# A change to a kernel

A Trainium2 kernel in raw Bass. Each change is traced through the code before it is run; then its result is given, and at the end why.

## The inputs

From the reference program:

~~~python
kernel_name = 'mk_seq_postln_d1_jaxref_r4_5dff55'
~~~

The reference program's inputs, by name, type and shape:

~~~text
L0_attn_x: float32 [4, 1024, 256]
L0_attn_in_proj_w: float32 [768, 256]
L0_attn_in_proj_b: float32 [768]
L0_attn_out_proj_w: float32 [256, 256]
L0_attn_out_proj_b: float32 [256]
L0_ffn_router_weight: float32 [16, 256]
L0_ffn_e_bias: float32 [16]
L0_ffn_gate_w: float32 [16, 128, 256]
L0_ffn_up_w: float32 [16, 128, 256]
L0_ffn_down_w: float32 [16, 256, 128]
L0_ffn_sh_gate_w: float32 [256, 256]
L0_ffn_sh_up_w: float32 [256, 256]
L0_ffn_sh_down_w: float32 [256, 256]
~~~

## The kernel

This version passes the check below. Parts that the changes do not touch are left out, as marked.

~~~python
import concourse.bass as bass
from concourse import mybir
from contextlib import ExitStack
from collections import defaultdict
F32 = mybir.dt.float32
F16 = mybir.dt.float16
I32 = mybir.dt.int32
U32 = mybir.dt.uint32
ALU = mybir.AluOpType
ACT = mybir.ActivationFunctionType
AX = mybir.AxisListType
P = 128
B, S, D = 4, 1024, 256
T = B * S
H, HD = 16, 16
WIN = 64
NE, I, NSH, TOPK = 16, 128, 2, 4
NX = NE + NSH
EPS = 1e-5
CH = 512
NC = T // CH
NT = CH // P
KD = D // P
NH2 = S // CH
BT = S // P
WSC = 64.0
BIG = 32768.0
HG = 4
NG = H // HG
NR = B * NG
VW = HG * (HD + 1)
MR = 112
SLOTS = [(qc, kt, max(qc * CH, kt * P - WIN)) for qc in range(NH2) for kt in range(S // P)
         if kt * P - WIN < (qc + 1) * CH]
NSL = len(SLOTS)
NST = NSL * HG
HALF = [max(i for i, sl in enumerate(SLOTS) if sl[0] == qc) for qc in range(NH2)]
MASKED = [i for i, (_, kt, q0) in enumerate(SLOTS) if kt * P + WIN > q0]
# ... lines 39 to 44 stand in the diff
NPB = [a + b for a, b in zip(NPS, NPR)]
UNITS_B = max(UNITS_OF)
# ... lines 47 to 49 left out
TILES_TO, ROUTED_TO, SHARED_TO = (before_group(a) for a in ([n for _, _, n in GROUPS], NPR, [n // 2 for n in NPS]))
REGS = 8
WCOL = 6 * D
NRES = 3
NGR = len(GROUPS)
# ... lines 55 to 60 left out
        for piece, (lo, hi) in enumerate([(0, min(w, CH)), (CH, w)]):
# ... lines 62 to 65 left out
UNITS = max_units()
NU = len(UNITS)
NEEDS = [0, next(u for u, (t, _, _, hi, _) in enumerate(UNITS) if t * P >= CH or hi > CH)]
SECOND = next(u for u, (t, *_) in enumerate(UNITS) if t * P >= CH)
TAIL = 4
FIXED = 256
def share(slot):
    cols = [(qc + 1) * CH - q0 + FIXED for qc, _, q0 in SLOTS]
    lo, hi = (NU * sum(cols[:n]) // sum(cols) for n in (slot, slot + 1))
    return [((n - TAIL) % NU, n >= TAIL) for n in range(lo, hi)]
# ... lines 76 to 81 stand in the diff
    pe = {}
    act, dve, pool, sp = (defaultdict(list) for _ in range(4))
    def put(job, h):
        while h in pe:
            h += 1
        pe[h] = job
        return h
    for G in range(NR):
        s0 = 2 * NSL * G
        for (g, half, at) in ((G, 1, s0 + 3), (G + 1, 0, s0 + 2 * FIRST + 1)):
            if g < NR:
# ... lines 93 to 95 left out
        for qc, at in ((0, s0 + 2 * (HALF[0] + 3) + 1), (1, s0 + 2 * NSL + 5 if G < NR - 1 else s0 + 2 * NSL + 1)):
            pe[at] = ("outT", G, qc)
            dve[at + 1].append(("normal", G, qc))
        if G + 2 < NR:
# ... lines 100 to 114 stand in the diff
            o = put(("ont", c, k), o + 1)
            act[o].append(("oh", c, k))
            dve[o + 1].append(("ol", c, k))
        y = o + 1 + gap
        for j in range(2):
            y = put(("yo", c, j), y + 1)
# ... lines 121 to 123 left out
        pool[y + 4].append(("rstd", c))
        act[y + 5].append(("norm", c))
# ... lines 126 to 135 stand in the diff
    ready, routed = {}, {}
    for g, (b, j0, tiles_) in enumerate(GROUPS):
        late = b == B - 1
        for c in sorted({chunk_of(g, t) for t in range(tiles_)}):
            e = span * (b + 1) + ((3 if late else 6) if c % NH2 else -9)
            sp[e - 1 if not late else tail - 14].append(("load_res", c))
            pool[e + 4 if not late else tail - 10].append(("add_bo", c))
            ready[c], at = chain(c, e, 0 if c == NC - 2 else 1)
# ... lines 144 to 146 left out
        q = put(("pos", g), at + gap * RPARTS + 2)
        for n in range(PPARTS):
# ... lines 149 to 163 stand in the diff
        order[g, n] = len(order)
        q = put(("gu", g, n), max([h, q + 1] + [y + 1 for y in second[1 - NHB:2 - NHB]]))
        gu_at.append(q)
        act[q].append(("tanh", g, n))
        dve[q + 1].append(("gate", g, n))
# ... lines 169 to 175 stand in the diff
            sp[y + 3].append(("store_y", g, n))
        elif n % NSH:
            y = put(("ysh", g, n), q + (5 if q < tail else 7))
# ... lines 179 to 181 left out
    for g in range(NGR):
        at = max(last[g] + 6, w)
        if g == B - 2:
# ... lines 185 to 192 stand in the diff
                c = chunk_of(g, t)
                dve[w + 2].append(("aggr2", c))
                pool[w + 3].append(("rstd2", c))
                act[w + 4].append(("norm2", c))
# ... lines 197 to 207 stand in the diff
    def __init__(self, eng):
        self.eng, self.known = eng, {}
    def wait_ge(self, sem, value):
        if value > self.known.get(id(sem), 0):
            self.eng.wait_ge(sem, value)
            self.known[id(sem)] = value
def attention_moe(nc, x, xT, winT, bqkT, bvr, woutT, bout, rwT, ebias, gwT, uwT, dwT, sgT, suT, sdT, out):
    with ExitStack() as ctx:
        q_dram = nc.dram_tensor("q_dram", [NH2, 2, B * D // 2, 2, CH], F16).ap()
        k_dram = nc.dram_tensor("k_dram", [NH2, 2, B * D // 2, 2, CH], F16).ap()
# ... lines 218 to 223 stand in the diff
                return where.enter_context(nc.sbuf_tensor(prefix + name, shape, dt))
            return sb
        att = attention_memory(opener(ctx, "a_"))
# ... lines 227 to 233 stand in the diff
    QS = [sb(f"QS{p}", [P, NH2, HG, CH], F16) for p in range(2)]
    KS = [sb(f"KS{p}", [P, NH2, HG // 2, CH], F16) for p in range(2)]
    VG = [sb(f"VG{p}", [P, BT, VW], F32) for p in range(2)]
    idb = sb("idb", [P, P], F16)
    tri = sb("tri", [P, P], F16)
    mx = sb("mx", [P, 2, NH2, HG, NT], F32)
    mT = [sb(f"mT{half}", [HG * NT, P], F16) for half in range(NH2)]
# ... lines 241 to 246 left out
    PT = [sb(f"PT{p}", [P, HG, CH], F32) for p in range(2)]
    O = sb("O", [P, NH2, NT, D], F32)
    W = sb("W", [P, NX, WCOL], F16)
    wo = zero.rearrange("p (k d) -> p k d", k=KD)
    woh = sb("woh", [P, KD, D], F16)
    wol = sb("wol", [P, KD, D], F16)
    rwf = sb("rwf", [P, KD, NE], F32)
    rwh = sb("rwh", [P, KD, NE], F16)
    rwl = sb("rwl", [P, KD, NE], F16)
    bo = sb("bo", [P, D], F32)
    eb = sb("eb", [P, NE], F32)
    mhalf = sb("mhalf", [P, NT], F32)
    lower = sb("lower", [P, NE, NE], F32)
    before = sb("before", [P, P], F16)
# ... lines 261 to 267 left out
def projection_memory(sb):
# ... lines 269 to 275 left out
    xh = [sb(f"xh{p}", [P, KD, CH], F16) for p in range(2)]
    xl = [sb(f"xl{p}", [P, KD, CH], F16) for p in range(2)]
    qkf = [sb(f"qkf{m}", [P, CH], F32) for m in range(4)]
    qk16 = [sb(f"qk16{p}", [P, 2, 4, CH], F16) for p in range(2)]
    vs = [sb(f"vs{p}", [P, NG, NT, HG * HD], F32) for p in range(2)]
    return xf, xh, xl, qkf, qk16, stage, winh, winl, bqk, bqs, bv, vs
def expert_memory(sb):
# ... lines 283 to 290 stand in the diff
    th = sb("th", [P, BT, NE], F32)
    sc = sb("sc", [P, BT, NE], F32)
    two = [sb(f"two{i}", [P, BT * 4, 2], F32) for i in range(2)]
    gs = sb("gs", [P, BT, 4], F32)
    gg = [sb(f"gg{i}", [P, BT, 4, 4], F32) for i in range(2)]
    rk = sb("rk", [P, BT, 4], F32)
    m8 = sb("m8", [P, BT, 8], F32)
    i8 = sb("i8", [P, BT, 8], U32)
    is_k = sb("is_k", [P, BT, TOPK, NE], F32)
    pick = sb("pick", [P, BT, TOPK, NE], F32)
    wk = [sb(f"wk{i}", [P, BT, TOPK], F32) for i in range(3)]
    tot = sb("tot", [P, BT], F32)
    full = sb("full", [P, NE, BT], F32)
# ... lines 304 to 312 left out
    slot = [sb(f"slot{i}", [P, BT, TOPK], U32) for i in range(3)]
    xt = [sb(f"xt{i}", [P, 4, 2 * P], F16) for i in range(3)]
    tq = [sb(f"tq{i}", [P, 2 * P], F32) for i in range(2)]
    ga = [sb(f"ga{i}", [P, 2 * P], F32) for i in range(2)]
    hf = [sb(f"hf{i}", [P, 2 * P], F32) for i in range(NHF)]
# ... lines 318 to 333 stand in the diff
    x_loaded = [pre["x_loaded0"], pre["x_loaded1"]]
    qk_written = [pre["qk_written0"], pre["qk_written1"]]
    v_written = [pre["v_written0"], pre["v_written1"]]
    s = sems("""zeroed stack_zero tri_done stack_const otb_zero v_ones stacked00 stacked01 stacked10 stacked11
# ... lines 338 to 349 stand in the diff
    raw_loaded = [s["raw_loaded0"], s["raw_loaded1"]]
    res_loaded = [f["res_loaded0"], f["res_loaded1"]]
    gathered = [f["gathered0"], f["gathered1"]]
    scattered = [f["scattered0"], f["scattered1"]]
# ... lines 354 to 361 stand in the diff
        j = i - LATE
        return late_tiles[j % NXL], xt_late[j % NXL], j // NXL * 16 + 16, i - NXL if j >= NXL else -1
    NM = 6
    EARLY = NU - TAIL
    SPREAD = [(c, m) for c in range(4, NC) for m in range(NM)]
    FIRST_S = {at: range(EARLY * n // len(SPREAD), EARLY * (n + 1) // len(SPREAD)) for n, at in enumerate(SPREAD)}
    BOTH_AT = next(at for at in SPREAD if FIRST_S[at].stop > SECOND)
# ... lines 369 to 375 stand in the diff
    def nth(g, n):
        return ORDER[g, n]
    def routed_nth(g, n):
        return ROUTED_TO[g] + n - NPS[g]
    def shared_nth(g, n):
        return SHARED_TO[g] + n // NSH
    def free_h(q):
        g, n = PAIRS[q]
        if n < NPS[g]:
            return f["ysh_ready"], shared_nth(g, n) + 1
        return f["y_ready"], routed_nth(g, n) + 1
    def last_shared(c):
        return max(nth(g, n) for g in range(NGR) for n in range(NPS[g]) if shared_place(g, n)[0] == c)
# ... lines 389 to 392 left out
    def residual_of(g, t, n):
        b, j0, _ = GROUPS[g]
        return R[b % NRES][:, j0 + t:j0 + t + n, :]
    def emptied(job):
# ... lines 397 to 399 left out
        if kind == "ST":
            return s["exp_done"], a[0] * NST + a[1] * HG + a[2] + 1
        if kind == "proj":
# ... lines 403 to 407 left out
        if kind == "ont":
            return f["ol_done"], a[0] * KD + a[1] + 1
# ... lines 410 to 416 stand in the diff
            return f["pos_copied"], a[0] + 1
# ... lines 418 to 421 left out
        if kind == "ysh":
# ... lines 423 to 428 stand in the diff
        @block.tensor
        def _(pe):
            on = Waits(pe)
            def take(ring, *job):
                at = RINGS[ring][turn[ring] % len(RINGS[ring])]
# ... lines 434 to 439 left out
            def scores(G, u):
                p, k = G % 2, G // 2
                t, piece, lo, hi, heads = UNITS[u]
# ... lines 443 to 454 left out
                mm.then_inc(s["s_ready"], 1)
            def scoresT(G, i, h):
# ... lines 457 to 461 left out
                pe.matmul(ps[:, 0:(qc + 1) * CH - q0],
                          KS[p][0:MR + 1, kt // NT, h % 2, kt % NT * P:kt % NT * P + P],
                          QS[p][0:MR + 1, qc, h, q0 - qc * CH:CH], start=True, stop=True).then_inc(s["st_ready"], 1)
            def weighted(G, i):
# ... lines 466 to 474 left out
                else:
                    on.wait_ge(s["exp_done"], G * NST + (i + 1) * HG)
# ... lines 477 to 486 left out
            def outT(ring, G, qc):
# ... lines 488 to 490 left out
                    mm = pe.transpose(ps[:, j * P:j * P + P], OTs[:, j * P:j * P + P], ident[:])
# ... lines 492 to 503 stand in the diff
                                if m < 4:
                                    mm = pe.matmul(ps[:], w[:, kk, m * P:m * P + P], xx[:, kk, :],
                                                   start=(n == 0), stop=(n == 5))
                                else:
                                    lo = (2 * (m - 4) + half) * P
                                    mm = pe.matmul(ps[:, half * D:half * D + D], xx[:, kk, lo:lo + P],
                                                   w[:, kk, 2 * D:3 * D], start=(n == 0), stop=(n == 5))
                                n += 1
                    mm.then_inc(pre["proj_ready"], 1)
                    for u in FIRST_S.get((c, m), ()):
                        scores(0, u)
                    if (c, m) == MAX_AT:
                        maxT("project", 0, 0)
            experts = {}
            def load_experts(b, n):
                on.wait_ge(f["unit_done"], b + 1)
                _, regs = nc.values_load_multi_w_load_instructions(
# ... lines 521 to 528 left out
            def fill(h):
# ... lines 530 to 545 left out
                elif what == "yo":
                    c, i = a
                    on.wait_ge(f["ol_done"], c * KD + KD)
# ... lines 549 to 557 left out
                    mm.then_inc(f["yo_ready"], 1)
                elif what == "x1t":
                    c, k = a
                    on.wait_ge(f["x1_done"], c * NT + NT)
                    ps = take(ring, "x1t", c, k)
                    for j in range(NT):
                        mm = pe.transpose(ps[:, j * P:j * P + P], x1_of(c)[:, j, k * P:k * P + P], ident[:])
# ... lines 565 to 571 stand in the diff
                        for o, w in ((x1h, rwh), (x1l, rwh), (x1h, rwl)):
                            for k in range(KD):
# ... lines 574 to 576 left out
                    mm.then_inc(f["lg_ready"], 1)
# ... lines 578 to 588 left out
                elif what == "gu":
                    b, n = a
# ... lines 591 to 597 stand in the diff
                    else:
                        i = routed_nth(b, n)
                        u = 2 * (n - NPS[b])
                        if u % REGS == 0:
                            load_experts(b, u)
                        tile, loaded, value, _ = rows_in(i)
# ... lines 604 to 618 left out
                    mm.then_inc(f["gu_ready"], 1)
# ... lines 620 to 630 left out
                elif what == "ysh":
# ... lines 632 to 635 left out
                    for v in range(2):
                        for z in range(NSH):
                            r = nth(b, n - NSH + 1 + z) % NHB
                            for i, (o, at) in enumerate(((hh, 4 * D), (hh, 5 * D), (hl, 4 * D))):
                                mm = pe.matmul(ps[:, v * D:v * D + D], o[r][:, v * P:v * P + P],
# ... lines 641 to 649 stand in the diff
            for G in range(NR):
                round_of[0] = G
                def some_scores(units):
                    for u, ahead in units:
                        if not ahead:
                            scores(G, u)
                        elif G + 1 < NR:
                            scores(G + 1, u)
# ... lines 658 to 675 left out
        def _(sp):
# ... lines 677 to 681 left out
            for k in range(KD):
                sp.dma_start(stage[:, k, :], winT.rearrange("(k p) n -> p k n", p=P)[:, k])\
                  .then_inc(pre[f"w_loaded{k}"], 16)
            sp.dma_start(bqk[:], bqkT).then_inc(pre["b_loaded"], 16)
# ... lines 686 to 688 left out
            def project(c):
                p = c % 2
                on.wait_ge(pre["qk_lo"], c * 4 + 4)
                for m in range(4):
                    at = c // 2 * (D // 2) + (m % 2) * HD * HG
                    dst = (q_dram, k_dram)[m // 2][p, :, at:at + HD * HG].rearrange("s d i t -> (d i) s t")
                    sp.dma_start(dst, qk16[p][:, :, m, :]).then_inc(qk_written[p], 16)
                on.wait_ge(pre["v_done"], c * NT + NT)
                sp.dma_start(v_dram[c // 2][:, :, p * NT:p * NT + NT, :], vs[p][:]).then_inc(v_written[p], 16)
# ... lines 698 to 709 left out
            def load_v(G):
                sp.dma_start(VG[G % 2][:, :, 0:HG * HD], v_dram[G // NG][:, G % NG]).then_inc(v_loaded[G % 2], 16)
# ... lines 712 to 715 left out
            def load_raw(n):
# ... lines 717 to 720 left out
                if n < NSH:
                    gs, us = (a.rearrange("(k p) (e i) -> k p e i", p=P, i=I)[:, :, n, :] for a in (sgT, suT))
                    src = sdT.rearrange("(e i) n -> e i n", i=I)[n]
                else:
                    gs, us = (a[:, n - NSH, :].rearrange("(k p) i -> k p i", p=P) for a in (gwT, uwT))
                    src = dwT[:, n - NSH, :]
                for kk in range(KD):
                    sp.dma_start(g[:, kk, :], gs[kk]).then_inc(raw_loaded[p], 16)
                    sp.dma_start(u[:, kk, :], us[kk]).then_inc(raw_loaded[p], 16)
                sp.dma_start(d, src).then_inc(raw_loaded[p], 16)
            def fill(h):
                for what, *a in SP_AT.get(h, ()):
                    if what == "put_max":
                        put_max(*a)
                    elif what == "stack":
                        G, half = a
                        on.wait_ge(s["st_ready"], (G - 2) * NST + (NST if half else FIRST * HG))
                        stack(G, half)
                    elif what == "load_v":
                        on.wait_ge(s["pv_done"], (a[0] - 1) * NSL)
# ... lines 741 to 743 left out
                    elif what == "fill_rows":
                        on.wait_ge(f["zero_done"], 1)
                        n, i = a[0] // 2, a[0] % 2
                        to = rows[i][n * 2 * P:n * 2 * P + 2 * P, :].rearrange("(p r) d -> p (r d)", p=P)
                        sp.dma_start(to, zero.bitcast(F16)).then_inc(f["rows_zero"], 16)
                    elif what == "load_res":
                        c, = a
# ... lines 751 to 756 stand in the diff
                        at = (n - NPS[b]) * 2 * P
                        on.wait_ge(*rows_of(b))
                        tile, loaded, _, past_user = rows_in(i)
# ... lines 760 to 765 stand in the diff
                        b, n = a
                        i = routed_nth(b, n)
                        at = (n - NPS[b]) * 2 * P
                        on.wait_ge(f["y_out"], i + 1)
                        sp.dma_start(outs[b % 2][at:at + 2 * P, :].rearrange("(v p) d -> p v d", p=P), ys[i % 3][:])\
# ... lines 771 to 776 left out
            project(0)
            project(1)
            for p in range(2):
# ... lines 780 to 791 stand in the diff
            sp.wait_ge(s["v_ones"], 2)
            load_v(0)
# ... lines 794 to 800 stand in the diff
                project(c)
            for p in range(2):
                sp.wait_ge(qk_written[p], 64 * (NC // 2))
                sp.wait_ge(v_written[p], 16 * (NC // 2))
            for h in range(END):
                fill(h)
            sp.wait_ge(f["out_written"], 16 * NC)
        @block.gpsimd
        def _(pool):
            on = Waits(pool)
            pool.memset(idb[:], 0.0).then_inc(s["zeroed"], 1)
            pool.memset(tri[:], 0.0).then_inc(s["zeroed"], 1)
            pool.wait_ge(s["zeroed"], 2)
            pool.affine_select(out=idb[:], in_=idb[:], compare_op=ALU.not_equal, fill=BIG, base=0,
                               pattern=[[-1, P]], channel_multiplier=1).then_inc(s["tri_done"], 1)
            pool.affine_select(out=tri[:], in_=tri[:], compare_op=ALU.is_ge, fill=-BIG, base=0,
                               pattern=[[-1, P]], channel_multiplier=1).then_inc(s["tri_done"], 1)
# ... lines 818 to 825 left out
            def split_x(c):
                p = c % 2
                on.wait_ge(pre["x_hi"], c + 1)
                pool.tensor_tensor(xl[p][:], xf[p][:], xh[p][:], op=ALU.subtract).then_inc(pre["x_split"], 1)
# ... lines 830 to 851 left out
            pool.wait_ge(f["w_loaded"], 64)
            def mask(G, i):
                qc, kt, q0 = SLOTS[i]
                w = min((qc + 1) * CH, kt * P + WIN) - q0
                for h in range(0, HG, 2):
                    on.wait_ge(s["exp_done"], G * NST + i * HG + h + 2)
# ... lines 858 to 860 left out
            def rstd_(w, c, var, eps, neg, power, done):
                on.wait_ge(var, c * NT + NT)
                pool.tensor_scalar(ve[w][:], mv[w][:, :, 1], EPS, None, op0=ALU.add).then_inc(eps, 1)
                pool.tensor_scalar(nm[w][:], mv[w][:, :, 0], -1.0, None, op0=ALU.mult).then_inc(neg, 1)
                on.wait_ge(eps, c + 1)
                pool.tensor_tensor(rstd[w][:], ve[w][:], mhalf[:], op=ALU.pow).then_inc(power, 1)
                on.wait_ge(neg, c + 1)
                on.wait_ge(power, c + 1)
                pool.tensor_tensor(nm[w][:], nm[w][:], rstd[w][:], op=ALU.mult).then_inc(done, 1)
            def fill(h):
                for what, *a in POOL_AT.get(h, ()):
# ... lines 872 to 877 left out
                    elif what == "rstd":
                        on.wait_ge(f["x1_done"], a[0] * NT)
# ... lines 880 to 884 left out
                    elif what == "row_lo":
                        c, = a
                        j = c % NH2 * NT
                        on.wait_ge(f["row_hi"], c + 1)
                        pool.tensor_tensor(XR[:, j:j + NT, D:2 * D], x1_of(c), XR[:, j:j + NT, 0:D], op=ALU.subtract)\
                            .then_inc(f["row_lo"], 1)
                    elif what == "scatter":
                        b, t, k = a
                        on.wait_ge(f["slot_done"], b + 1)
                        on.wait_ge(f["row_lo"], chunk_of(b, GROUPS[b][2] - 1) + 1)
                        on.wait_ge(f["rows_zero"], UNITS_B * 16)
                        if b >= 2:
                            on.wait_ge(f["gu_ready"], nth(b - 2, NPB[b - 2] - 1) + 1)
                        at = GROUPS[b][1] + t
                        pool.indirect_dma_start(rows[b % 2], bass.IndirectOffsetOnAxis(ap=slot[b % 3][:, at, k:k + 1],
                                                axis=0), XR[:, at, :], None).then_inc(scattered[b % 2], 16)
# ... lines 901 to 916 left out
        def _(act):
            on = Waits(act)
            def load_x(c, p):
                on.wait_ge(pre["x_split"], c - 1)
                act.dma_start(xf[p][:], xT[:, c * CH:c * CH + CH].rearrange("(k p) t -> p k t", p=P))\
                   .then_inc(x_loaded[p], 16)
            def hi_x(c):
# ... lines 924 to 926 left out
                act.copy(xh[p][:], xf[p][:]).then_inc(pre["x_hi"], 1)
            hi_x(0)
            for k in range(KD):
                act.wait_ge(pre[f"w_loaded{k}"], 16)
# ... lines 931 to 953 left out
            def exp(G, i, h):
                qc, kt, q0 = SLOTS[i]
                on.wait_ge(s["st_ready"], G * NST + i * HG + h + 1)
                if h == 0:
                    on.wait_ge(s["pv_done"], G * NSL + i - 1)
# ... lines 959 to 961 left out
            def out_copy(G, qc):
                on.wait_ge(s["pv_done"], G * NSL + HALF[qc] + 1)
                on.wait_ge(s["ott_ready"], G * NH2 + qc)
                act.copy(OTs[:], otbank[:]).then_inc(s["ot_done"], 1)
            act.wait_ge(f["w_loaded"], 64)
            act.mul(rwh[:], rwf[:], WSC).then_inc(f["rw_hi"], 1)
            act.mul(woh[:], wo[:], WSC).then_inc(f["rw_hi"], 1)
            def fill(h):
                for what, *a in ACT_AT.get(h, ()):
# ... lines 971 to 978 left out
                    elif what == "oh":
                        c, k = a
                        on.wait_ge(f["ont_ready"], c * KD + k + 1)
                        on.wait_ge(f["yo_ready"], c * 2)
                        act.copy(Oh[:, k, :], bank("ont", c, k)[:]).then_inc(f["oh_done"], 1)
                    elif what == "row_hi":
                        c, = a
                        j = c % NH2 * NT
# ... lines 987 to 997 stand in the diff
                    elif what == "th":
                        c, = a
                        j = c % NH2 * NT
                        on.wait_ge(f["lg_ready"], c + 1)
                        on.wait_ge(f["wk_done"], c // NH2)
                        act.activation(th[:, j:j + NT, :].rearrange("p j e -> p (j e)"),
                                       bank("lg", c)[:, 0:NT * NE], ACT.Tanh, scale=0.5 / WSC)\
                           .then_inc(f["th_done"], 1)
                    elif what == "norm":
                        c, = a
                        on.wait_ge(f["rstd_done"], c + 1)
                        for j in range(NT):
                            act.activation(x1_of(c)[:, j, :], x1_of(c)[:, j, :], ACT.Identity, bias=nm[0][:, j:j + 1],
                                           scale=rstd[0][:, j:j + 1]).then_inc(f["x1_done"], 1)
                    elif what == "norm2":
                        c, = a
                        on.wait_ge(f["rstd2_done"], c + 1)
                        for j in range(NT):
                            act.activation(x1_of(c)[:, j, :], x1_of(c)[:, j, :], ACT.Identity, bias=nm[1][:, j:j + 1],
                                           scale=rstd[1][:, j:j + 1]).then_inc(f["out_ready"], 1)
                    elif what == "tanh":
                        q = nth(*a)
                        on.wait_ge(f["gu_ready"], q + 1)
# ... lines 1021 to 1055 left out
        def _(dve):
# ... lines 1057 to 1067 left out
            def smax(G, u):
                t, piece, lo, hi, heads = UNITS[u]
                n, w = len(heads), hi - lo
                on.wait_ge(s["s_ready"], G * NU + u + 1)
# ... lines 1072 to 1076 left out
            def both(G, half):
                on.wait_ge(s["max_done"], G * NU + (NU if half else SECOND))
# ... lines 1079 to 1100 left out
            dve.wait_ge(pre["qk_f32"], NC * 4)
# ... lines 1102 to 1107 left out
            def normal(G, qc):
# ... lines 1109 to 1112 left out
                dve.reciprocal(rec[:].unsqueeze(3), o[:, :, :, HD:HD + 1]).then_inc(s["rec_done"], 1)
# ... lines 1114 to 1119 left out
            routed = [0]
            def route(r, part):
                _, j0, n = GROUPS[r]
                tc, sr, gr, kr = (a[:, j0:j0 + n] for a in (th, sc, gs, rk))
                def link(ins, last=True):
                    routed[0] += 1
                    ins.then_inc(f["route_step"], 1)
                    if last:
                        dve.wait_ge(f["route_step"], routed[0])
# ... lines 1129 to 1168 left out
            def place(b, part):
# ... lines 1170 to 1174 left out
                _, j0, n = GROUPS[b]
# ... lines 1176 to 1224 left out
            def fill(h):
                for what, *a in DVE_AT.get(h, ()):
# ... lines 1227 to 1239 left out
                    elif what == "ol":
                        c, k = a
                        on.wait_ge(f["oh_done"], c * KD + k + 1)
                        dve.tensor_tensor(Ol[:, k, :], bank("ont", c, k)[:], Oh[:, k, :], op=ALU.subtract)\
                           .then_inc(f["ol_done"], 1)
                    elif what == "z":
                        c, i = a
                        on.wait_ge(f["yo_ready"], c * 2 + i + 1)
                        on.wait_ge(f["bo_added"], c + 1)
                        zz = x1_of(c)[:, 2 * i:2 * i + 2, :].rearrange("p j n -> p (j n)")
                        dve.scalar_tensor_tensor(zz, bank("yo", c, i)[:], 1.0 / WSC, zz, op0=ALU.mult, op1=ALU.add)\
                           .then_inc(f["z_done"], 1)
                    elif what == "stats":
                        c, i = a
                        on.wait_ge(f["z_done"], c * 2 + i + 1)
                        for j in range(2 * i, 2 * i + 2):
                            dve.bn_stats(st[0][:, j, :], x1_of(c)[:, j, :]).then_inc(f["stats_done"], 1)
                    elif what == "aggr":
                        c, = a
                        on.wait_ge(f["stats_done"], c * NT + NT)
                        on.wait_ge(f["rstd_done"], c)
                        for j in range(NT):
                            dve.bn_aggr(mv[0][:, j, :], st[0][:, j, :]).then_inc(f["var_done"], 1)
# ... lines 1263 to 1269 stand in the diff
                        route(*a)
                    elif what == "place":
# ... lines 1272 to 1294 left out
                    elif what == "add_shared":
# ... lines 1296 to 1298 left out
                        on.wait_ge(f["row_lo"], c + 1)
# ... lines 1300 to 1302 left out
                    elif what == "combine":
# ... lines 1304 to 1309 left out
                        for k in range(TOPK):
# ... lines 1311 to 1313 left out
                            on.wait_ge(f["comb_step"], i * TOPK + k + 1)
                        dve.sem_inc(f["comb_done"], 1)
                    elif what == "stats2":
                        b, t = a
                        dve.bn_stats(st[1][:, t % NT, :], residual_of(b, t, 1).squeeze(1)).then_inc(f["stats2_done"], 1)
                    elif what == "aggr2":
# ... lines 1320 to 1322 left out
                        for j in range(NT):
                            dve.bn_aggr(mv[1][:, j, :], st[1][:, j, :]).then_inc(f["var2_done"], 1)
# ... lines 1325 to 1381 left out
~~~

## The check

Each version is built for the chip and then run in the instruction-level simulator with its race detector on. The run must end, and the outputs must be finite and agree with the reference within bounds. A version can fail by a data race, a semaphore race, a deadlock, NaN or inf, wrong values, a read of memory that it has not written, or a refusal by the build. The simulator fills memory that was never written with NaN and refuses most reads of bytes that still belong to an earlier tile.

## Change 1, to the kernel above

~~~diff
--- before.py
+++ after.py
@@ -39,6 +39,7 @@
 FIRST = 1 + max(i for i, (qc, kt, _) in enumerate(SLOTS) if qc == 0 or kt < CH // P)
 ATT = NR * NSL
 GROUPS = [(b, 0, BT) for b in range(B - 1)] + [(B - 1, half * NT, NT) for half in range(NH2)]
+LATE_X1 = NC - NH2
 UNITS_OF = [TOPK * n + NE for _, _, n in GROUPS]
 NPS = [n // 2 * NSH for _, _, n in GROUPS]
 NPR = [u // 2 for u in UNITS_OF]
@@ -76,6 +77,8 @@
 def chunk_of(g, tile):
     b, j0, _ = GROUPS[g]
     return b * NH2 + (j0 + tile) // NT
+def steps_of(g, n):
+    return n if g < B - 1 else n * 2 // 3
 def shared_place(g, n):
     return chunk_of(g, n // NSH * 2), n // NSH * 2 % NT
 def plan():
@@ -100,15 +103,15 @@
             sp[s0 + 2 * FIRST + 1].append(("stack", G + 2, 0))
             sp[s0 + 2 * NSL].append(("stack", G + 2, 1))
         if G + 1 < NR:
-            sp[s0 + 4].append(("load_v", G + 1))
+            sp[s0 + 7].append(("load_v", G + 1))
     for n in range(NX):
-        at = 2 * (n // 3 * NSL + 4 * (n % 3) + 1)
+        at = 2 * (n // 3 * NSL + 4 * (n % 3) + 3)
         sp[at].append(("raw", n))
         act[at + 6].append(("split_hi", n))
         dve[at + 8].append(("split_lo", n))
     dve[2 * NSL].append(("zero",))
     for n in range(UNITS_B):
-        sp[2 * NSL + 8 + n].append(("fill_rows", n))
+        sp[2 * NSL * (1 + n // 16) + 9 + n % 16].append(("fill_rows", n))
     span, tail = 2 * NSL * NG, 2 * ATT
     def chain(c, o, gap):
         for k in range(KD):
@@ -126,10 +129,15 @@
         act[y + 6].append(("row_hi", c))
         pool[y + 7].append(("row_lo", c))
         t = y + 4 + gap
-        for k in range(KD):
-            t = put(("x1t", c, k), t + 1)
-            act[t].append(("x1h", c, k))
-            dve[t + 1].append(("x1l", c, k))
+        if c < LATE_X1:
+            sp[y + 8].append(("put_x1", c))
+            sp[y + 10].append(("load_x1", c))
+            t = y + 17
+        else:
+            for k in range(KD):
+                t = put(("x1t", c, k), t + 1)
+                act[t].append(("x1h", c, k))
+                dve[t + 1].append(("x1l", c, k))
         g = put(("lg", c), t + 2 + gap)
         act[g].append(("th", c))
         return t + 3, g
@@ -149,15 +157,15 @@
             dve[q + 1 + n].append(("place", g, n))
         for t in range(tiles_):
             for k in range(TOPK):
-                pool[q + 4 + (t * TOPK + k) * 2 // 3].append(("scatter", g, t, k))
-        routed[g] = q + 4 + tiles_ * TOPK * 2 // 3
+                pool[q + 4 + steps_of(g, t * TOPK + k)].append(("scatter", g, t, k))
+        routed[g] = q + 4 + steps_of(g, tiles_ * TOPK)
     wanted, order = [], {}
     for g in range(NGR):
         for n in range(NPS[g]):
             c, tile = shared_place(g, n)
             wanted.append((ready[c] + tile * 5, g, n))
         lo = routed[g] + 5
-        hi = routed[g + 1] - 7 if g + 2 < NGR and g < B - 2 else tail if g == B - 2 else lo
+        hi = routed[g + 1] - 7 if g < B - 2 else LEFT + tail if g == B - 2 else lo + SPACE * NPR[g]
         wanted += [(lo + (hi - lo) * n // NPR[g], g, NPS[g] + n) for n in range(NPR[g])]
     q, last, second, gu_at = -1, {}, [], []
     for h, g, n in sorted(wanted):
@@ -169,7 +177,7 @@
         act[q + 2].append(("hh", g, n))
         dve[q + 3].append(("hl", g, n))
         if n >= NPS[g]:
-            sp[q - (5 if q < tail + 10 else 10)].append(("load_rows", g, n))
+            sp[q - (5 if q < tail + 10 else 8)].append(("load_rows", g, n))
             last[g] = y = put(("y", g, n), q + (5 if q < tail else 7))
             second.append(y)
             act[y + 1].append(("y_out", g, n))
@@ -185,8 +193,8 @@
             at = max(at, routed[NGR - 1] + 1)
         for t in range(GROUPS[g][2]):
             for k in range(TOPK):
-                pool[at + (t * TOPK + k) * 2 // 3].append(("gather", g, t, k))
-            w = at + (t * TOPK + TOPK) * 2 // 3 + 3
+                pool[at + steps_of(g, t * TOPK + k)].append(("gather", g, t, k))
+            w = at + steps_of(g, t * TOPK + TOPK) + 3
             dve[w].append(("combine", g, t))
             dve[w + 1].append(("stats2", g, t))
             if t % NT == NT - 1:
@@ -197,11 +205,14 @@
                 sp[w + 5].append(("store", c))
     end = 1 + max(max(a) for a in (pe, act, dve, pool, sp))
     return pe, act, dve, pool, sp, end, order, gu_at
+WARM = 14
 RPARTS = 5
+LEFT = 0
+SPACE = 2
 PPARTS = 5
 PE_AT, ACT_AT, DVE_AT, POOL_AT, SP_AT, END, ORDER, GU_AT = plan()
 PAIRS = list(ORDER)
-NXT, NXL = 3, 8
+NXT, NXL = 3, 5
 ROUTED = [q for q, (g, n) in enumerate(PAIRS) if n >= NPS[g]]
 LATE = next(i for i, q in enumerate(ROUTED) if GU_AT[q] >= 2 * ATT + 10)
 class Waits:
@@ -218,6 +229,7 @@
         v_dram = nc.dram_tensor("v_dram", [B, P, NG, BT, HG * HD], F32).ap()
         rows = [nc.dram_tensor(f"rows{i}", [ROWS, 2 * D], F16).ap() for i in range(2)]
         outs = [nc.dram_tensor(f"outs{i}", [ROWS, D], F32).ap() for i in range(2)]
+        x1_dram = [nc.dram_tensor(f"x1_dram{i}", [CH, 2 * D], F16).ap() for i in range(2)]
         banks = [ctx.enter_context(nc.psum_tensor(f"bank{i}", [P, CH], F32)) for i in range(8)]
         def opener(where, prefix):
             def sb(name, shape, dt):
@@ -227,7 +239,7 @@
         with ExitStack() as st:
             proj = projection_memory(opener(st, "p_"))
         moe = expert_memory(opener(ctx, "e_"))
-        program(nc, ctx, banks, att, proj, moe, q_dram, k_dram, v_dram, rows, outs, x, xT, winT, bqkT, bvr, woutT,
+        program(nc, ctx, banks, att, proj, moe, q_dram, k_dram, v_dram, x1_dram, rows, outs, x, xT, winT, bqkT, bvr, woutT,
                 bout, rwT, ebias, gwT, uwT, dwT, sgT, suT, sdT, out)
 def attention_memory(sb):
     ident = sb("ident", [P, P], F32)
@@ -283,8 +295,7 @@
     R = [sb(f"R{i}", [P, BT, D], F32) for i in range(NRES)]
     Oh = sb("Oh", [P, KD, CH], F16)
     Ol = sb("Ol", [P, KD, CH], F16)
-    x1h = sb("x1h", [P, KD, S], F16)
-    x1l = sb("x1l", [P, KD, S], F16)
+    x1hl = sb("x1hl", [P, 2 * KD, S], F16)
     XR = sb("XR", [P, BT, 2 * D], F16)
     st, mv, ve, rstd, nm = ([sb(f"{n}{w}", [P, *shape], F32) for w in range(2)] for n, shape in
                             (("st", (NT, 6)), ("mv", (NT, 2)), ("ve", (NT,)), ("rstd", (NT,)), ("nm", (NT,))))
@@ -318,16 +329,16 @@
     hh = [sb(f"hh{i}", [P, 2 * P], F16) for i in range(NHB)]
     hl = [sb(f"hl{i}", [P, 2 * P], F16) for i in range(NHB)]
     ys = [sb(f"ys{i}", [P, 2, D], F32) for i in range(3)]
-    return (R, Oh, Ol, x1h, x1l, XR, st, mv, ve, rstd, nm, th, sc, two, gs, gg, rk, m8, i8, is_k, pick, wk, tot, full,
+    return (R, Oh, Ol, x1hl, XR, st, mv, ve, rstd, nm, th, sc, two, gs, gg, rk, m8, i8, is_k, pick, wk, tot, full,
             tiles, low, start, ends, counts, spos, past, unit, expert, slot, xt, tq, ga, hf, hh, hl, ys)
-def program(nc, ctx, banks, att, proj, moe, q_dram, k_dram, v_dram, rows, outs, x, xT, winT, bqkT, bvr, woutT, bout,
+def program(nc, ctx, banks, att, proj, moe, q_dram, k_dram, v_dram, x1_dram, rows, outs, x, xT, winT, bqkT, bvr, woutT, bout,
             rwT, ebias, gwT, uwT, dwT, sgT, suT, sdT, out):
     def sems(names, prefix):
         return {n: ctx.enter_context(nc.semaphore(prefix + n)) for n in names.split()}
     (ident, QS, KS, VG, idb, tri, mx, mT, OTs, rec, raw, zero, yg, PT, O, W, wo, woh, wol, rwf, rwh, rwl, bo, eb, mhalf,
      lower, before, ones, steps, experts16, index, M) = att
     xf, xh, xl, qkf, qk16, stage, winh, winl, bqk, bqs, bv, vs = proj
-    (R, Oh, Ol, x1h, x1l, XR, st, mv, ve, rstd, nm, th, sc, two, gs, gg, rk, m8, i8, is_k, pick, wk, tot, full,
+    (R, Oh, Ol, x1hl, XR, st, mv, ve, rstd, nm, th, sc, two, gs, gg, rk, m8, i8, is_k, pick, wk, tot, full,
      tiles, low, start, ends, counts, spos, past, unit, expert, slot, xt, tq, ga, hf, hh, hl, ys) = moe
     pre = sems("""w_loaded0 w_loaded1 b_loaded w_hi w_lo bias_done ident_zero ident_done x_loaded0 x_loaded1 x_hi
         x_split proj_ready qk_f32 qk_hi qk_lo v_done qk_written0 qk_written1 v_written0 v_written1""", "p_")
@@ -338,12 +349,12 @@
         negmax00 negmax01 negmax10 negmax11 v_loaded0 v_loaded1 s_ready masked max_done both_max mT_ready
         mT_done st_ready exp_done pv_done ot_done ott_ready rec_done o_done raw_loaded0 raw_loaded1 w_hi w_lo""", "a_")
     f = sems("""w_loaded consts rw_hi rw_lo zero_done rows_zero res_loaded0 res_loaded1 bo_added ont_ready oh_done
-        ol_done yo_ready z_done stats_done var_done eps_done neg_done pow_done rstd_done x1_done row_hi row_lo x1t_ready x1h_done
+        ol_done yo_ready z_done stats_done var_done eps_done neg_done pow_done rstd_done x1_done row_hi row_lo x1_put0 x1_put1 x1_loaded0 x1_loaded1 x1t_ready x1h_done
         x1l_done lg_ready th_done route_step picked pos_ready pos_copied place_step slot_done unit_done wk_done scattered0 scattered1
         gu_ready tanh_done ga_done h_done hh_done hl_done y_ready ysh_ready y_out sh_added y_stored0 y_stored1 y_stored2
         gathered0 gathered1 comb_step comb_done stats2_done var2_done eps2_done neg2_done pow2_done rstd2_done out_ready out_written
         xt_loaded0 xt_loaded1 xt_loaded2
-        xt_late0 xt_late1 xt_late2 xt_late3 xt_late4 xt_late5 xt_late6 xt_late7""", "e_")
+        xt_late0 xt_late1 xt_late2 xt_late3 xt_late4""", "e_")
     v_loaded = [s["v_loaded0"], s["v_loaded1"]]
     stacked = [[s[f"stacked{half}{p}"] for p in range(2)] for half in range(NH2)]
     negmax = [[s[f"negmax{half}{p}"] for p in range(2)] for half in range(NH2)]
@@ -354,8 +365,12 @@
     y_stored = [f[f"y_stored{i}"] for i in range(3)]
     xt_loaded = [f[f"xt_loaded{i}"] for i in range(NXT)]
     xt_late = [f[f"xt_late{i}"] for i in range(NXL)]
-    late_tiles = [a[:].rearrange("p h t -> p (h t)").bitcast(F16)[:, i * 4 * 2 * P:(i + 1) * 4 * 2 * P]
-                  .rearrange("p (k t) -> p k t", k=4) for a in PT for i in range(NXL // 2)]
+    flat = [a[:].rearrange("p a h t -> p (a h t)") for a in (QS[0], QS[1], *KS)]
+    x1h, x1l = x1hl[:, 0:KD], x1hl[:, KD:2 * KD]
+    x1_put = [f["x1_put0"], f["x1_put1"]]
+    x1_loaded = [f["x1_loaded0"], f["x1_loaded1"]]
+    late_tiles = [a.rearrange("p (k t) -> p k t", k=4) for a in (flat[2][:, 2 * CH:4 * CH], flat[3][:, 0:2 * CH],
+                  flat[3][:, 2 * CH:4 * CH], PT[0][:, 3, :].bitcast(F16), PT[1][:, 3, :].bitcast(F16))]
     def rows_in(i):
         if i < LATE:
             return xt[i % NXT][:], xt_loaded[i % NXT], i // NXT * 16 + 16, i - NXT
@@ -369,7 +384,7 @@
     MAX_AT = next(at for at in SPREAD if at > BOTH_AT and at[1] < 4)
     NRAW = 2 * KD + 1
     otbank = banks[6]
-    RINGS = {"s_first": [0, 1, 2], "st_first": [3, 4, 5], "first": [7], "scores": [0, 1, 2, 3, 4], "other": [5, 7], "project": [5, 6, 7], "gates": [0, 1], "ups": [2, 3],
+    RINGS = {"s_first": [0, 1, 2], "st_first": [3, 4, 5], "first": [7], "scores": [0, 1, 2, 3, 4], "other": [5, 7], "project": [5, 6, 7],
              "end": [5, 7, 0, 1, 2, 3, 4]}
     turn = dict.fromkeys(RINGS, 0)
     holder, bank_of = {}, {}
@@ -410,7 +425,7 @@
         if kind == "yo":
             return f["z_done"], a[0] * 2 + a[1] + 1
         if kind == "x1t":
-            return f["x1l_done"], a[0] * KD + a[1] + 1
+            return f["x1l_done"], (a[0] - LATE_X1) * KD + a[1] + 1
         if kind == "lg":
             return f["th_done"], a[0] + 1
         if kind == "pos":
@@ -423,6 +438,10 @@
             return f["sh_added"], shared_nth(*a) + 1
     def bank(*job):
         return banks[bank_of[job]]
+    def x1_halves(c):
+        if c < LATE_X1:
+            return x1_loaded[c % 2], c // 2 * 16 + 16
+        return f["x1l_done"], (c - LATE_X1) * KD + KD
     def x1_of(c):
         return R[c // NH2 % NRES][:, c % NH2 * NT:c % NH2 * NT + NT, :]
     with nc.Block() as block:
@@ -492,12 +511,14 @@
                 mm.then_inc(s["ott_ready"], 1)
             def project(c):
                 p = c % 2
-                on.wait_ge(pre["x_split"], c + 1)
+                on.wait_ge(pre["x_hi"], c + 1)
                 for m in range(NM):
                     ps = take("project", "proj", c, m)
                     for half in range(1 if m < 4 else 2):
                         n = 0
                         for w, xx in ((winh, xh[p]), (winh, xl[p]), (winl, xh[p])):
+                            if xx is xl[p]:
+                                on.wait_ge(pre["x_split"], c + 1)
                             if w is winl:
                                 on.wait_ge(pre["w_lo"], KD)
                             for kk in range(KD):
@@ -565,7 +586,7 @@
                     mm.then_inc(f["x1t_ready"], 1)
                 elif what == "lg":
                     c, = a
-                    on.wait_ge(f["x1l_done"], c * KD + KD)
+                    on.wait_ge(*x1_halves(c))
                     ps = take(ring, "lg", c)
                     for j in range(NT):
                         n, at = 0, c % NH2 * CH + j * P
@@ -591,7 +612,7 @@
                     if n < NPS[b]:
                         c, tile = shared_place(b, n)
                         at, v = c % NH2 * CH + tile * P, 2 * P
-                        on.wait_ge(f["x1l_done"], c * KD + KD)
+                        on.wait_ge(*x1_halves(c))
                         on.wait_ge(s["w_lo"], NSH)
                         tall = [(x1h[:, k, at:at + v], x1l[:, k, at:at + v]) for k in range(KD)]
                         cols = [(NE + n % NSH, 0, v, tall)]
@@ -641,9 +662,12 @@
                                                weights(NE + z, at, D), start=(z == 0 and i == 0),
                                                stop=(z == NSH - 1 and i == 2))
                     mm.then_inc(f["ysh_ready"], 1)
+            pe.wait_ge(s["tri_done"], 2)
+            for n in range(WARM):
+                pe.matmul(banks[0][:].rearrange("p (n k) -> p n k", k=P), idb[:],
+                          tri[:].unsqueeze(1).to_broadcast([P, CH // P, P]), start=True, stop=True)
             pe.wait_ge(pre["w_hi"], KD)
             pe.wait_ge(pre["ident_done"], 1)
-            pe.wait_ge(s["tri_done"], 2)
             for c in range(NC):
                 project(c)
             pe.wait_ge(f["consts"], 4)
@@ -751,6 +775,24 @@
                         on.wait_ge(f["out_written"], (c - NRES * NH2 + 1) * 16)
                         sp.dma_start(x1_of(c), x[c * CH:c * CH + CH, :].rearrange("(j p) n -> p j n", p=P))\
                           .then_inc(res_loaded[c % 2], 16)
+                    elif what == "put_x1":
+                        c, = a
+                        on.wait_ge(f["row_hi"], c + 1)
+                        on.wait_ge(f["row_lo"], c + 1)
+                        if c >= 2:
+                            on.wait_ge(x1_loaded[c % 2], c // 2 * 16)
+                        j = c % NH2 * NT
+                        sp.dma_start(x1_dram[c % 2].rearrange("(j p) n -> p j n", p=P), XR[:, j:j + NT, :])\
+                          .then_inc(x1_put[c % 2], 16)
+                    elif what == "load_x1":
+                        c, = a
+                        at = c % NH2 * CH
+                        on.wait_ge(x1_put[c % 2], c // 2 * 16 + 16)
+                        if c >= NH2:
+                            on.wait_ge(f["lg_ready"], c - 1)
+                            on.wait_ge(f["gu_ready"], last_shared(c - NH2) + 1)
+                        sp.dma_start_transpose(x1hl[:, :, at:at + CH], x1_dram[c % 2][:, :])\
+                          .then_inc(x1_loaded[c % 2], 16)
                     elif what == "load_rows":
                         b, n = a
                         i = routed_nth(b, n)
@@ -760,6 +802,8 @@
                         if past_user >= 0:
                             on.wait_ge(f["gu_ready"], ROUTED[past_user] + 1)
                         if i >= LATE:
+                            on.wait_ge(s["st_ready"], NR * NST)
+                            on.wait_ge(s["s_ready"], NR * NU)
                             on.wait_ge(s["pv_done"], NR * NSL)
                         sp.dma_start_transpose(tile, rows[b % 2][at:at + 2 * P, :]).then_inc(loaded, 16)
                     elif what == "store_y":
@@ -780,12 +824,8 @@
                 sp.wait_ge(qk_written[p], 64)
             sp.wait_ge(s["stack_const"], 4)
             stack(0, 0)
+            project(2)
             stack(0, 1)
-            project(2)
-            sp.dma_start(wo[:], woutT.rearrange("(k p) n -> p k n", p=P)).then_inc(f["w_loaded"], 16)
-            sp.dma_start(rwf[:], rwT.rearrange("(k p) n -> p k n", p=P)).then_inc(f["w_loaded"], 16)
-            sp.dma_start(bo[:], bout.partition_broadcast(P)).then_inc(f["w_loaded"], 16)
-            sp.dma_start(eb[:], ebias.partition_broadcast(P)).then_inc(f["w_loaded"], 16)
             project(3)
             for p in range(2):
                 sp.wait_ge(v_written[p], 16)
@@ -794,7 +834,12 @@
             stack(1, 0)
             project(4)
             stack(1, 1)
-            for c in range(5, MAX_AT[0] + 1):
+            project(5)
+            sp.dma_start(wo[:], woutT.rearrange("(k p) n -> p k n", p=P)).then_inc(f["w_loaded"], 16)
+            sp.dma_start(rwf[:], rwT.rearrange("(k p) n -> p k n", p=P)).then_inc(f["w_loaded"], 16)
+            sp.dma_start(bo[:], bout.partition_broadcast(P)).then_inc(f["w_loaded"], 16)
+            sp.dma_start(eb[:], ebias.partition_broadcast(P)).then_inc(f["w_loaded"], 16)
+            for c in range(6, MAX_AT[0] + 1):
                 project(c)
             put_max(0, 0)
             for c in range(MAX_AT[0] + 1, NC):
@@ -987,11 +1032,12 @@
                         on.wait_ge(f["x1_done"], c * NT + NT)
                         if c >= NH2:
                             on.wait_ge(*rows_of(c // NH2 - 1))
+                            on.wait_ge(x1_put[c % 2], c // 2 * 16)
                         act.copy(XR[:, j:j + NT, 0:D], x1_of(c)).then_inc(f["row_hi"], 1)
                     elif what == "x1h":
                         c, k = a
                         at = c % NH2 * CH
-                        on.wait_ge(f["x1t_ready"], c * KD + k + 1)
+                        on.wait_ge(f["x1t_ready"], (c - LATE_X1) * KD + k + 1)
                         if c >= NH2:
                             on.wait_ge(f["gu_ready"], last_shared(c - NH2) + 1)
                         act.copy(x1h[:, k, at:at + CH], bank("x1t", c, k)[:]).then_inc(f["x1h_done"], 1)
@@ -1263,7 +1309,7 @@
                     elif what == "x1l":
                         c, k = a
                         at = c % NH2 * CH
-                        on.wait_ge(f["x1h_done"], c * KD + k + 1)
+                        on.wait_ge(f["x1h_done"], (c - LATE_X1) * KD + k + 1)
                         dve.tensor_tensor(x1l[:, k, at:at + CH], bank("x1t", c, k)[:], x1h[:, k, at:at + CH],
                                           op=ALU.subtract).then_inc(f["x1l_done"], 1)
                     elif what == "route":
~~~

### Trace

1. Hunks in order.
- Plan: `LATE_X1 = NC - NH2 = 6`; `steps_of`; `load_v`, `raw` and `fill_rows` slots moved. Chunks below 6 swap PE transposes for `put_x1`/`load_x1`. Scatter and gather slots, the spread of the routed pairs and the `load_rows` lead change.
- `NXL` 8 to 5, `WARM`, `LEFT`, `SPACE`.
- `x1_dram` (two DRAM tensors [512, 512] F16); `x1hl` [128, 4, 1024] F16 replaces `x1h` and `x1l`; four semaphores added, three `xt_late` removed.
- `late_tiles` now lie in KS[0], KS[1] and head 3 of each PT; rings "gates" and "ups" removed.
- `x1t_ready`, `x1h_done`, `x1l_done` counts shifted by `LATE_X1`; `x1_halves` added.
- PE `project` waits `x_hi`, then `x_split`; warm matmuls into bank 0.
- SP: two new jobs, two new late waits, reordered preamble.
- ACT `row_hi` waits `x1_put`.

2. Data through `x1_dram`. `put_x1` sends `XR[:, j:j+NT, :]` [128, 4, 512] to rows `(j p)`, so row t is token t, with columns 0-255 the high half and 256-511 the low half. The transpose gives out[p, k, t] = in[t, 128k + p]. Blocks 0-1 are high and 2-3 low, matching `x1h, x1l = x1hl[:, 0:KD], x1hl[:, KD:2 * KD]`. `row_lo` is x1 minus the high copy, the same difference as the old `x1l`. The values agree. The operands are 2-byte, 128 partitions, issued from SP into SBUF at multiples of 1024 bytes, which the Trainium skill's DMA transpose constraints allow. The existing `load_rows` has the same form, [256, 512] into [128, 4, 256].

3. Could two transpose streams overlap? The skill warns of silent corruption across streams. `load_x1` and `load_rows` are both issued by `sp`, one stream; the Pool scatter does not transpose. Closed.

4. Orders for chunks 0, 2, 4 (parity 0). `put_x1(0)` waits `row_hi` and `row_lo` at 1; `x1_put0` reaches 16; `load_x1(0)` waits 16; `x1_loaded0` reaches 16. `put_x1(2)` waits `x1_loaded0 >= 16` before overwriting the DRAM, and `load_x1(2)` waits `x1_put0 >= 32`. `put_x1(4)` waits 32. Each semaphore has one DMA in flight, so no partial increments mix.
XR reuse: `row_hi(c)` waits `x1_put[c % 2] >= c // 2 * 16`. For c=6 that is 48, exactly puts 0, 2, 4; for c=7 also 48. The scatter's read is covered by `rows_of(c // NH2 - 1)`.
x1hl reuse: `load_x1(2)` waits `lg_ready >= 1` (chunk 0) and the last shared `gu` of chunk 0. For c=6 ACT writes after `gu_ready` of chunk 4's last shared pair, which is wanted about ten slots after lg(4) on the same PE queue, where matmuls complete in order. Closed.

5. Shifted counts. x1t(6,0) gives `x1t_ready` 1; x1h waits 1; x1l waits `x1h_done` 1; lg(6) waits `x1l_done` (6-6)*2+2 = 2. For chunk 7 the values are 3, 4 and 4. `emptied` uses the same shift. Chunks 0-5 need at most 48 on `x1_loaded`, and three loads supply it. No wait exceeds its supply.

6. Late tiles. KS[0] flattens to 2*2*512 = 2048 F16; a slice of 1024 becomes 4 x 256. `PT[0][:, 3, :]` is 512 F32, or 1024 F16. The five tiles are disjoint. Could `scoresT` or `scores` still read KS? The added lines `on.wait_ge(s["st_ready"], NR * NST)` and `on.wait_ge(s["s_ready"], NR * NU)` follow every such matmul, and `pv_done` at `NR * NSL` covers PT. Those matmuls themselves waited for the stack DMAs and for exp. j = i - LATE: j=5 reuses tile 0, target 32, past user i-5. The index agrees with `NXL`.

7. Does `project` read `xl` early? The pair order is (winh, xh), (winh, xl), (winl, xh). `if xx is xl[p]` waits `x_split >= c + 1` before the second. `x_hi` rises once per chunk with the ACT copy. `proj_ready` still follows `x_split`, so a reuse of xh or xl gated on it keeps its meaning.

8. Warm matmuls. idb and tri are complete at `tri_done >= 2`, awaited first; Pool needs nothing from PE for them. The output is 4*128 = 512 fp32, one bank, `start=True`. Values are 0 or -32768*32768, finite. Bank 0 is next written through "s_first", by PE in order with a fresh start; projection uses 5, 6, 7. The missing increment is harmless, since other engines touch bank 0 only after waiting for increments of later matmuls, and matmuls complete in order. Closed.

9. SP preamble. Both `qk_written[p] >= 64` waits precede `stack(0, 0)`, so project(2) between the two stacks cannot stand in for chunks 0 and 1, and it writes batch 1's DRAM range. The `wo`/`rwf` loads now follow project(5). Could project(5) need them? It waits `qk_lo` 24 and `v_done`; the printed ACT and Pool `w_loaded` waits of 64 follow the projection sections, whose bodies are partly left out. Would project(5) run twice? Only with `MAX_AT[0] == 4`. `max_units` is left out, but BOTH_AT comes after the first-half query tiles, roughly a third of the units, which over 24 places starting at c=4 lies in chunk 5 or later. The loop from 6 then skips nothing.

10. Slot moves. NSL = 5+8 = 13, so span is 104 and tail 416. `fill_rows` ends near slot 102, before the first scatter near 147. `raw` 17 falls at 152, before the first routed pairs. `load_v` at s0+7 still precedes round G+1 at s0+26. `load_x1` at y+10 precedes lg near y+20. Its shared-gu wait is on a chunk one batch earlier, about 80 slots back. No cycle appears here.

11. Tail. With 32 gather steps for group 2 starting after `routed[4]`, and groups 3 and 4 now interleaved by `SPACE`, can group 4's y work block gather(2)? The two share `outs[0]`. The printed `store_y` waits only `y_out`; the `y_out`, gather and combine bodies and the depth of `yg` are left out. An order through ACT could form a cycle if `yg` is shallow and group 4's first y precedes the late combines. Group 4's first pair queues behind group 2, the shared pairs and half of group 3, which pushes it late. The printed lines neither show a cycle nor fully exclude one.

12. Late loads lead by 8 slots and wait on the pair five before. In the tail a pair takes about two PE slots (gu and y), so that gu lies at or before the load's slot. Earlier loads precede it on SP. No cycle follows. Removed rings "gates" and "ups" appear in no printed `take`; the gu take is left out.

13. Ranking. No certain fault was met. The riskiest new access is `load_x1` overwriting x1hl and rereading `x1_dram`, closed by `on.wait_ge(x1_put[c % 2], c // 2 * 16 + 16)` and the `lg_ready`/`gu_ready` waits. The remaining doubt is a scheduling cycle in the tail. The forecast is a pass.

Verdict before the run: it passes the check (chance of passing: 71 in 100).

### Result

The version deadlocked.

~~~text
DeadlockException: Deadlock detected!
simulate(): machine quiescent with 7 timeline(s) still parked — deadlock:
  Core 0: SP waits for PE, PE waits for SP.
  Core 0: SP is stuck at I-24265 (DmaTransposeAnt, kernel.py:808): e_gu_ready (Sem196) is 112 and must be >= 116. PE I-19582 (Matmult, kernel.py:636) would add 1, but comes 40 instructions after I-19462, where PE is stuck; 23 more instructions would add to it.
  Core 0: PE is stuck at I-19462 (EventSemaphore, just before kernel.py:636): e_xt_late4 (Sem228) is 64 and must be >= 96. SP I-24265 (DmaTransposeAnt, kernel.py:808) would add 16, but SP is stuck at it; 4 more instructions would add to it.
  Core 0: ACT is stuck at I-29122 (Activation, kernel.py:1084): e_y_stored0 (Sem206) is 384 and must be >= 400. SP I-24268 (DMACopy, kernel.py:814) would add 16, but comes 2 instructions after I-24265, where SP is stuck; 10 more instructions would add to it.
  Core 0: PL is stuck at I-25899 (RegisterMove, just before kernel.py:952): e_comb_done (Sem212) is 19 and must be >= 20. DVE I-32907 (EventSemaphore, just before kernel.py:1364) would add 1, but comes 8 instructions after I-32893, where DVE is stuck; 12 more instructions would add to it.
  Core 0: DVE is stuck at I-32893 (EventSemaphore, just before kernel.py:1339): e_hh_done (Sem200) is 110 and must be >= 111. ACT I-29124 (TensorCopy, kernel.py:1076) would add 1, but comes 1 instruction after I-29122, where ACT is stuck; 25 more instructions would add to it.
~~~

## Trying a fix

SP waits in `load_rows` for `gu_ready` 116; PE, after 112, waits for `xt_late4` 96. With all 32 shared pairs issued, those 112 hold 80 routed ones: 72 of groups 0 to 2 and 8 of group 3. Next comes group 4's first, which `routed_nth` numbers 72+16 = 88. With `LATE` 59, j is 29: tile 4, target 96. Its past user 83 means `ROUTED[83]` = 115, hence 116, in issue order. The new `lo + SPACE * NPR[g]` spreads group 3 past group 4's `lo`; formerly all of group 3 sorted first. `ys[i % 3]`, `y_out` and `free_h` assume the same order. One repair is to make group number and issue order agree. Starting each group no earlier than the previous `hi` mends every user, likely including left-out gather counts; renumbering `routed_nth` would not mend waits for whole groups.

~~~diff
--- before.py
+++ after.py
@@ -160,10 +160,10 @@
                 pool[q + 4 + steps_of(g, t * TOPK + k)].append(("scatter", g, t, k))
         routed[g] = q + 4 + steps_of(g, tiles_ * TOPK)
-    wanted, order = [], {}
+    wanted, order, hi = [], {}, 0
     for g in range(NGR):
         for n in range(NPS[g]):
             c, tile = shared_place(g, n)
             wanted.append((ready[c] + tile * 5, g, n))
-        lo = routed[g] + 5
+        lo = max(routed[g] + 5, hi)
         hi = routed[g + 1] - 7 if g < B - 2 else LEFT + tail if g == B - 2 else lo + SPACE * NPR[g]
         wanted += [(lo + (hi - lo) * n // NPR[g], g, NPS[g] + n) for n in range(NPR[g])]
~~~

Groups 0 to 3 keep their wanted slots, since each previous `hi` lies below their `lo`; only group 4 moves behind group 3. Index 88 then has past user 83 in group 3, already issued. Spacing of two slots keeps the five-tile reuse behind the eight-slot load lead. No memory, semaphore or value changes. The remaining risk is a second tail cycle or a race in left-out gather or `y_out` code, though group 4 writing `outs[0]` later makes that reuse safer. Chance of passing: 83 in 100.

The patched version passed the check.

The run confirms that ordering the groups ends the deadlock; the patched version was not run on a chip. It cures the fault and gives up the interleaving of group 3's and group 4's routed pairs, keeping `SPACE`. That index 83 is "already issued" holds only of the order: the load of index 88 may still wait for it. The gather counts, and the verdict on renumbering that rests on them, were guesses at left-out lines.

## Why change 1 failed

The rule comes from the code: `ROUTED[past_user]` takes a position in issue order, while `routed_nth` gives one in group order, so the two may be mixed only while routed pairs run group by group. Before the change `else lo` protected this. A chip would be harmed too: SP and PE wait on each other, and the Trainium skill's page on debugging hangs lists unsatisfiable semaphore waits as a cause.

The trace in hindsight. Step 12 failed: "In the tail a pair takes about two PE slots (gu and y), so that gu lies at or before the load's slot." It assumed that the pair five before in i also ran five earlier. Its next sentence, "Earlier loads precede it on SP", failed with it: SP stops at the load of i = 88 with i = 83 still unloaded. Step 6 had closed the same point with "The index agrees with `NXL`", checking the slot, the target and the past user's i, but not the order of execution. Step 11 even stated that groups 3 and 4 were "now interleaved by `SPACE`", then pursued `outs` and `yg` instead.

Comparing `ROUTED_TO[g] + n - NPS[g]` with `ROUTED = [q for q, (g, n) in enumerate(PAIRS) if n >= NPS[g]]` would have shown group order against execution order. The two chunks' starts, -9 and 3, lie 12 slots apart before the gap terms, which rest partly on left-out lines, against a spread of group 3's wanted slots to lo+30.

Step 11's `outs` doubt was not the fault, and the patched version did not deadlock.

To carry over. When a schedule change lets two groups' jobs interleave, compare the index that picks ring slots and semaphore targets with the order of execution. A past user found by one order and counted in the other can lie after its own successor.
